# A change to a kernel

A Trainium2 kernel in Tile. Each change is traced through the code before it is run; then its result is given, and at the end why.

## The inputs

From the reference program:

~~~python
kernel_name = 'mk_adj_preln_d4_adj_256_d86bb6'
~~~

The reference program's inputs, by name, type and shape:

~~~text
x: float32 [128, 64, 256]
adj: float32 [64, 64]
L0_gnn_W1: float32 [512, 256]
L0_gnn_b1: float32 [512]
L0_gnn_g1: float32 [512]
L0_gnn_be1: float32 [512]
L0_gnn_W2: float32 [256, 512]
L0_gnn_b2: float32 [256]
L0_gnn_g2: float32 [256]
L0_gnn_be2: float32 [256]
L1_gnn_Wg0: float32 [256, 256]
L1_gnn_bg0: float32 [256]
L1_gnn_Wg1: float32 [256, 256]
L1_gnn_bg1: float32 [256]
L1_gnn_Wih: float32 [4, 1024, 256]
L1_gnn_Whh: float32 [4, 1024, 256]
L1_gnn_bih: float32 [4, 1024]
L1_gnn_bhh: float32 [4, 1024]
L2_gnn_Wqkv: float32 [256, 768]
L2_gnn_Wo: float32 [256, 256]
L3_gnn_W: float32 [256, 768]
~~~

## The kernel

This version passes the check below. Parts that the changes do not touch are left out, as marked.

~~~python
from contextlib import ExitStack
import concourse.bass as bass
import concourse.tile as tile
from concourse import mybir
from concourse.masks import make_identity
from concourse._compat import with_exitstack
F32 = mybir.dt.float32
AF = mybir.ActivationFunctionType
OP = mybir.AluOpType
AX = mybir.AxisListType
P = 128
EPS = 1e-5
# ... lines 13 to 36 left out
):
    nc = tc.nc
    B, T, D = x.shape
    H0 = w1t.shape[1]
    KD = D // P
    KH = H0 // P
    G = 4 * D
    KG = G // P
    SKIP = wih_t.shape[0]
    HEADS = 4
    HD = D // HEADS
    CH = 512
    NJ = CH // P
    NB = CH // T
    NCH = B * T // CH
    SUP = 2
    Q = P // 32
# ... lines 54 to 56 left out
    const = ctx.enter_context(tc.tile_pool(name="const", bufs=1))
    res = ctx.enter_context(tc.tile_pool(name="res", bufs=1))
    small = ctx.enter_context(tc.tile_pool(name="small", bufs=4))
    def pool(name, bufs, side="left"):
        stack = ExitStack()
        return stack.enter_context(tc.tile_pool(name=name, bufs=bufs, side=side,
# ... lines 63 to 70 left out
    def bank(name, tag="ps"):
        return psum[0][0].tile([P, CH], F32, tag=tag, name=name, bufs=psum[0][1][tag])
# ... lines 73 to 78 left out
        nc.gpsimd.tensor_scalar(dst, src, eps, None, op0=OP.add)
# ... lines 80 to 100 left out
        nc.vector.tensor_scalar(rows, an, dinv, None, op0=OP.mult)
# ... lines 102 to 117 left out
        ps = bank(f"idle_{name}")
        for i in range(n):
            nc.tensor.transpose(ps[:, :P], ident, ident)
    def ln_stats(src, name, tiles=range(NJ)):
# ... lines 122 to 141 left out
    def ln_apply(dst, src, mv, rstd, name, tiles=range(NJ), by_pool=False):
# ... lines 143 to 164 left out
        banks = [bank(f"agg{e}_{name}").rearrange("p (k j t) -> p k j t", j=NJ, t=T) for e in range(2)]
# ... lines 166 to 183 left out
    def to_tokens(src, name):
        banks = [bank(f"at{h}_{name}") for h in range(NJ // 2)]
        for j in range(NJ):
            for k in range(KD):
                f = j % 2 * D + k * P
                nc.tensor.transpose(banks[j // 2][:, f : f + P], src(k, j), ident)
        return banks
    dram = ctx.enter_context(tc.tile_pool(name="dram", bufs=4, space=bass.MemoryType.DRAM))
    def put(mid, name, tag="far", bufs=12):
        far = dram.tile([P, Q, CH * KD // Q], F32, tag=tag, name=f"far_{name}", bufs=bufs)
        nc.sync.dma_start(far, mid)
        return far
    def get(dst, far):
        src = far.rearrange("(a t) b n -> b t a n", a=Q)
        for b in range(Q):
            nc.sync.dma_start(dst[b * 32 : (b + 1) * 32], src[b])
    def reorder(dst, far, pairs):
        for i in range(2):
            for e in range(2):
                q = 2 * i + e if pairs else 2 * e + i
                v = far.rearrange("(x y n) (z r) d -> x y n z (r d)", x=2, y=2, r=2)
# ... lines 205 to 214 left out
    def add_squares(dst, base, src):
        for h in range(2):
            q = slice(h * Q // 2, (h + 1) * Q // 2)
            def part(a):
                return a.rearrange("p j (k q c) -> p q (j k) c", k=KD, q=Q)[:, q]
            nc.vector.tensor_add(part(dst), part(base), src[:, q].rearrange("p q (n c) -> p q n c", c=32))
    def bn_steps(stats, bn, pool, name, biased):
        n = stats.shape[1]
        mv = pool.tile([P, n, 2], F32, name=f"mv_{name}")
        sc = pool.tile([P, n], F32, name=f"sc_{name}")
        sh = pool.tile([P, n], F32, name=f"sh_{name}")
        for m in range(n):
            one = slice(m, m + 1)
            nc.vector.bn_aggr(mv[:, m, :], stats[:, m, :, :].rearrange("p c s -> p (c s)"))
            rsqrt(sc[:, one], mv[:, m, 1:2], EPS)
            yield
            if not biased:
                nc.vector.tensor_add(mv[:, m, 0:1], mv[:, m, 0:1], bn[:, 0, one])
            nc.vector.tensor_mul(sc[:, one], sc[:, one], bn[:, 1, one])
            nc.vector.tensor_mul(sh[:, one], mv[:, m, 0:1], sc[:, one])
            nc.vector.tensor_sub(sh[:, one], bn[:, 2, one], sh[:, one])
            if not biased:
                nc.vector.scalar_tensor_tensor(sh[:, one], bn[:, 0, one], sc[:, one], sh[:, one],
                                               op0=OP.mult, op1=OP.add)
            yield sc, sh
    def differences(engine, dst, b11, b12, b21, b22, third=None):
        t1, t2, t3, t4 = dst
        return [lambda: engine.tensor_tensor(t1, b12, b11, OP.subtract),
                lambda: ((third or engine).tensor_tensor(t3, b22, b12, OP.subtract),
                         engine.tensor_tensor(t2, b22, t1, OP.subtract)),
                lambda: engine.tensor_tensor(t4, b21, t2, OP.subtract)]
    GATES = (0, 2, 3, 1)
# ... lines 247 to 254 stand in the diff
    w0, close_w0 = pool("w0", 1)
    l0, close_l0 = pool("l0", 2)
    setup, close_setup = pool("setup", 1, "right")
    w1_sb = w0.tile([P, KD, H0], F32, name="w1_sb")
    st1 = w0.tile([P, KH, NCH, 6], F32, name="st1")
    z1, z1whole, h1, hs, aggs = {}, {}, {}, {}, {}
    xts, shifts = {}, {}
    halves2 = [slice(0, CH // 2), slice(CH // 2, CH)]
    def load0(c):
        if c < NCH:
            xts[c] = l0.tile([P, NJ, D], F32, tag="xt", name=f"xt_{c}", bufs=3)
# ... lines 266 to 268 left out
    def shift0(c, late):
        for mv, rstd in late:
            nmr = small.tile([P, NJ], F32, tag=f"ln_nmr{NJ}", name=f"nmr_a{c}")
            nc.gpsimd.tensor_tensor(nmr, mv[:, :, 0], rstd, OP.mult)
            nc.gpsimd.tensor_scalar(nmr, nmr, -1.0, None, op0=OP.mult)
            shifts[c] = rstd, nmr
    def apply0(c, *tiles):
        if c >= NCH:
            return
        if c not in hs:
            hs[c] = l0.tile([P, NJ, D], F32, tag="h", name=f"h_{c}")
        rstd, nmr = shifts[c]
        for j in tiles:
            nc.scalar.activation(hs[c][:, j, :], xts[c][:, j, :], AF.Relu, bias=nmr[:, j : j + 1],
                                 scale=rstd[:, j : j + 1])
    def aggregate0(c, by_both=True):
        aggs[c] = l0.tile([P, KD, CH], F32, tag="agg", name=f"agg_{c}")
        dst = aggs[c].rearrange("p k (j e t) -> p e (k j) t", e=2, t=T)
        for e, ps in enumerate(aggregate(hs.pop(c), ahat_t, f"a{c}")):
            if by_both and e == 0:
                nc.vector.tensor_copy(dst[:, e], ps)
            else:
                nc.scalar.copy(dst[:, e], ps)
    def new_z1(c):
        lo = res.tile([P, KD, CH], F32, tag=f"r{c}", name=f"z1a_{c}")
        hi = z1b.tile([P, KH - KD, CH], F32, tag=f"z{c}", name=f"z1b_{c}")
# ... lines 295 to 299 left out
    def block1(c, m, agg):
        ps = bank(f"z1_{c}_{m}")
# ... lines 302 to 304 left out
        nc.scalar.copy(z1[c][m], ps)
    class Seven1:
        def __init__(self, c):
            self.c, self.banks = c, {}
            agg = aggs.pop(c)
            b = {(k, j): agg[:, k, halves2[j]] for k in range(KD) for j in range(2)}
            t = l0b.tile([P, KH, CH], F32, tag="h1", name=f"t1_{c}").rearrange("p k n -> p (k n)")
# ... lines 312 to 316 left out
        def product(self, kind, tag):
            first = tag not in self.banks
            if first:
                self.banks[tag] = bank(f"{tag}1_{self.c}")
            for i in range(2):
                if kind in (1, 2, 4):
                    m, k = {1: (0, 0), 2: (0, 1), 4: (1, 1)}[kind]
                    w = w1_sb[:, k, (2 * m + i) * P : (2 * m + i + 1) * P]
                else:
                    w = w1_sums[:, {5: 0, 6: 1, 7: 2, 3: 3}[kind], i * P : (i + 1) * P]
                nc.tensor.matmul(self.banks[tag][:, i * CH // 2 : (i + 1) * CH // 2], w, self.at[kind],
                                 start=first and not i, stop=True, skip_group_check=True)
        def part(self, m, j):
            return z1whole[self.c][m][:, :, halves2[j]]
        def ps(self, tag):
            return self.banks[tag].rearrange("p (i n) -> p i n", i=2)
        def copy(self, m, j, tag):
            nc.scalar.copy(self.part(m, j), self.ps(tag))
# ... lines 335 to 343 left out
        banks = {(c, m): bank(f"z2_{c}_{m}") for c in chunks for m in range(KD)}
# ... lines 345 to 355 left out
    class Seven2:
# ... lines 357 to 370 left out
        def product(self, kind, tag):
            first = tag not in self.banks
            if first:
                self.banks[tag] = bank(f"{tag}2_{self.c}")[:, : CH // 2]
            for k in range(KH // 2):
                if kind in (1, 2, 4):
                    m, i = {1: (0, 0), 2: (0, 1), 4: (1, 1)}[kind]
                    w = w2_sb[:, i * KH // 2 + k, m * P : (m + 1) * P]
                else:
                    w = w2_sums[:, {5: 0, 6: 1, 7: 2, 3: 3}[kind], k, :]
                right = self.at[kind] if hasattr(self, "at") else self.b[{1: (0, 0), 2: (1, 0)}[kind]]
                nc.tensor.matmul(self.banks[tag], w, right[:, k, :], start=first and not k, stop=True,
                                 skip_group_check=True)
        def part(self, m, j):
            return z2[self.c][:, m, halves2[j]]
        def copy(self, m, j, tag):
            nc.scalar.copy(self.part(m, j), self.banks[tag])
# ... lines 388 to 391 left out
    with tc.manual_schedule(engines={mybir.EngineType.PE, mybir.EngineType.DVE,
# ... lines 393 to 404 left out
        for c in range(2):
            hs[c] = l0.tile([P, NJ, D], F32, tag="h", name=f"h_{c}")
# ... lines 407 to 411 left out
        parts = [range(2 * i, 2 * i + 2) for i in range(2)]
# ... lines 413 to 415 left out
        an = setup.tile([P, P], F32, name="an")
# ... lines 417 to 434 left out
        for m in range(KH):
            if 2 * m == KH:
                aggregate0(1)
                hs[2] = l0.tile([P, NJ, D], F32, tag="h", name="h_2")
# ... lines 439 to 458 left out
    with tc.manual_schedule(engines={mybir.EngineType.PE, mybir.EngineType.DVE,
# ... lines 460 to 464 left out
        for _ in range(NJ):
# ... lines 466 to 485 left out
        more = sums_of(w2_sums, w2_sb.rearrange("p (i k) (m f) -> p i m k f", i=2, m=KD))
        for c in range(2, NCH - 1):
# ... lines 488 to 519 left out
            if c > 6 and more:
                more.pop(0)()
            if z:
                stats1(c - 1, 2, 3)
            a.product(6, "X")
            a.copy(0, 1, "X")
            apply0(c + 2, 3)
            a.product(3, "Y")
# ... lines 528 to 530 left out
        agg = aggs.pop(c)
        for m in range(KH):
            if not m:
                a.product(7, "X")
                a.add(1, 1, "X")
                stats1(c - 1, 0, 1)
            if m == 1:
                a.product(4, "X")
                a.copy(1, 0, "X")
# ... lines 540 to 544 left out
            else:
                sc1, sh1 = next(steps1)
# ... lines 547 to 551 left out
            next(steps1)
        sc1, sh1 = next(steps1)
# ... lines 554 to 556 left out
    with tc.manual_schedule(engines={mybir.EngineType.PE}):
        banks = product2([0, 1], True)
        close_l0()
        stage, close_stage = pool("stage", 1)
        wqkv_sb = stage.tile([P, KD, 3 * D], F32, name="wqkv_sb")
        wo_sb = stage.tile([P, KD, D], F32, name="wo_sb")
        bg0_sb = stage.tile([P, D], F32, name="bg0_sb")
        bg1_sb = const.tile([P, D], F32, name="bg1_sb")
        wg1_st = stage.tile([P, KD, D], F32, name="wg1_st")
        nc.sync.dma_start(wqkv_sb, wqkv.rearrange("(k p) f -> p k f", p=P))
        nc.sync.dma_start(wo_sb, wo.rearrange("(k p) f -> p k f", p=P))
# ... lines 568 to 570 left out
        wt = stage.tile([P, 3 * KD, D], F32, name="wt")
        c1 = stage.tile([P, KD, P], F32, name="c1")
        def weight_transposes(blocks):
            for f in blocks:
                ps = bank(f"wt_{f}")
                for k in range(KD):
# ... lines 577 to 582 stand in the diff
                nc.tensor.matmul(ps[:, :P], bg0_sb[:, m * P : (m + 1) * P], adjt_bd, start=True,
                                 stop=True)
# ... lines 585 to 618 stand in the diff
        sevens = {c: Seven2(c) for c in range(2, NCH - 1)}
# ... lines 620 to 628 stand in the diff
                for f in a.sums:
                    f()
                for m in range(KD):
                    result2(0, m, banks[0, m])
            if b:
                b.relu(0)
            if z:
                z.product(7, "X")
# ... lines 637 to 639 left out
            a.product(1, "X")
            a.copy(0, 0, "X")
            if z:
                z.stats(0)
            a.product(5, "Y")
            a.copy(1, 1, "Y")
# ... lines 646 to 651 left out
            if z:
                z.product(4, "X")
                z.copy(1, 0, "X")
# ... lines 655 to 659 left out
                z.stats(1)
            a.product(6, "X")
            a.copy(0, 1, "X")
            if b:
                b.sums[1]()
            else:
# ... lines 666 to 673 stand in the diff
                b.sums[2]()
            if c in (3, 4):
                for m in range(KD):
                    stats2(c - 3, m)
        weight_transposes(range(2))
        a.product(7, "X")
# ... lines 680 to 682 left out
        a.product(4, "X")
        a.copy(1, 0, "X")
        a.stats(1)
    tc.no_sync_barrier()
    with tc.manual_schedule(engines={mybir.EngineType.PE}):
        c = NCH - 1
        banks = product2([c], False)
        for m in range(KD):
            nc.vector.bn_stats(st2[:, m, c, :], banks[c, m])
            nc.scalar.copy(z2[c][:, m, :], banks[c, m])
        *_, (sc2, sh2) = bn_steps(st2, bn2_sb, const, "bn2", False)
# ... lines 694 to 699 left out
    w1, close_w1 = pool("w1", 1)
    l1, close_l1 = pool("l1", 2)
    l1r, close_l1r = pool("l1r", 2, "right")
    wg0_sb = w1.tile([P, KD, D], F32, name="wg0_sb")
    wg1_sb = w1.tile([P, KD, D], F32, name="wg1_sb")
    nc.sync.dma_start(wg0_sb, wg0.rearrange("(k p) f -> p k f", p=P))
    nc.sync.dma_start(wg1_sb, wg1.rearrange("(k p) f -> p k f", p=P))
    bias = const.tile([P, SKIP, KG], F32, name="bias")
# ... lines 708 to 717 stand in the diff
        for _ in range(min(n, len(coming))):
            p, q = coming.pop(0)
            wsets[p, q] = w1.tile([P, 15, P], F32, tag="wset", name=f"wset_{p}_{q}", bufs=6)
            nc.sync.dma_start(wsets[p, q], wfar[p, q])
    hTs = {}
    def scaled(y, c, m):
        one = slice(m, m + 1)
        if c == 0 and not m or c == 1:
            nc.scalar.activation(y[:, m, :], z2[c][:, m, :], AF.Identity, bias=sh2[:, one],
                                 scale=sc2[:, one])
        else:
            nc.vector.tensor_scalar(y[:, m, :], z2[c][:, m, :], sc2[:, one], sh2[:, one],
                                    op0=OP.mult, op1=OP.add)
    def conv_tile(c):
        t = l1.tile([P, KD * CH], F32, tag="cv", name=f"cv_{c}", bufs=2)
        return t.rearrange("p (k n) -> p k n", k=KD), t.rearrange("p (j d) -> p j d", d=D)
    def by_batch(agg):
        return agg.rearrange("p k (j e t) -> p e (k j) t", e=2, t=T)
    def product_v(c, agg):
        banks = [bank(f"v1_{c}_{m}") for m in range(KD)]
# ... lines 738 to 742 left out
    def bounded(v, banks):
        for m in range(KD):
            nc.vector.tensor_tensor(v[:, m, :].rearrange("p (j n) -> p j n", n=P),
                                    banks[m].rearrange("p (j n) -> p j n", n=P),
                                    nc1[:, m, None, :].to_broadcast([P, NJ, P]), OP.max)
    def product_u(c, v):
        banks = [bank(f"u1_{c}_{t}").rearrange("p (j d) -> p j d", d=D) for t in range(NJ // 2)]
# ... lines 750 to 754 left out
    def biased(u, banks):
        for t, ps in enumerate(banks):
            nc.vector.tensor_add(u[:, 2 * t : 2 * t + 2, :], ps, c2[:, None, :].to_broadcast([P, 2, D]))
    def to_hT(c, e, ps):
        hT = hTs[c // SUP].rearrange("p k (t i j e) -> p i e k j t", i=SUP, j=NJ, e=2)[:, c % SUP]
        for k in range(KD):
            nc.scalar.activation(hT[:, e, k], ps.rearrange("p (k j) t -> p k j t", k=KD)[:, k], AF.Relu)
    def first_convolutions(c):
# ... lines 763 to 767 left out
        banks = to_tokens(lambda k, j: y[:, k, j * P : (j + 1) * P], f"b{c}")
        yield
        xs[c] = res.tile([P, NJ, D], F32, tag=f"r{c}", name=f"xs_{c}")
        parts, stats = [range(2 * i, 2 * i + 2) for i in range(2)], []
        for i, ps in enumerate(banks):
            t = slice(2 * i, 2 * i + 2)
            nc.vector.tensor_add(xs[c][:, t, :], xt[:, t, :], ps.rearrange("p (j d) -> p j d", d=D))
            stats.append(ln_stats(xs[c], f"b{c}{i}", parts[i]))
            if not i:
                yield
        for i, part in enumerate(parts):
            ln_apply(h, xs[c], *stats[i], f"b{c}{i}", part)
            yield
        for e, ps in enumerate(aggregate(h, adjt_bd, f"b{c}")):
            if e:
                nc.scalar.copy(by_batch(y)[:, e], ps)
            else:
                nc.vector.tensor_copy(by_batch(y)[:, e], ps)
        yield
        v = early[:, SUP + c]
        bounded(v, product_v(c, y))
        yield
        biased(h, product_u(c, v))
        yield
        for e, ps in enumerate(aggregate(h, adjt_bd, f"c{c}")):
            to_hT(c, e, ps)
        yield
    def convolutions(c):
# ... lines 796 to 798 left out
        mid = res.tile([P, Q, CH * KD // Q], F32, tag=f"r{c}", name=f"ym_{c}")
# ... lines 800 to 803 left out
        far = put(mid, f"y{c}")
        dst = y.rearrange("p k (q n) -> p (k q) n", q=2)
        get(dst, far)
        xs[c] = res.tile([P, NJ, D], F32, tag=f"r{c}", name=f"xs_{c}")
        nc.sync.dma_start(xs[c], xr[c])
        yield
        add_squares(xs[c], xs[c], dst)
        yield
        stats = ln_stats(xs[c], f"b{c}")
        yield
        yield from apply_halves(h, xs[c], stats, f"b{c}")
        banks = aggregate(h, adjt_bd, f"b{c}")
        yield
        for e, ps in enumerate(banks):
            nc.vector.tensor_copy(by_batch(y)[:, e], ps)
        yield
        banks = product_v(c, y)
        yield
        bounded(y, banks)
        yield
        banks = product_u(c, y)
        yield
        biased(h, banks)
        yield
        banks = aggregate(h, adjt_bd, f"c{c}")
        yield
        for e, ps in enumerate(banks):
# ... lines 831 to 837 stand in the diff
        m = n // 2
        bs = bias[:, p - 1, :]
        odd = nw % 2
        inner = nb // 2 if odd else nb
        def cols(s):
            return slice(s, s + (nw - 1) * p + 1, p)
        def tokens(k, s, j):
            v = hv[:, k, cols(s), :]
            if odd:
                return v[:, :, j * inner : (j + 1) * inner]
            return v[:, j * nw // 2 : (j + 1) * nw // 2, :]
        def folded(t):
            return t.rearrange("p (a b) -> p a b", b=inner)
        def columns_of(t):
            return t.rearrange("p (j a b) -> p j a b", j=2, b=inner)
        def natural(t):
            if odd:
                return t.rearrange("p a (j b) -> p j a b", j=2)
# ... lines 856 to 863 stand in the diff
            nc.scalar.activation(gate(q, c, part), src, AF.Tanh if q == 2 else AF.Sigmoid,
                                 bias=bs[:, q * KD + c : q * KD + c + 1])
        halves = [slice(0, m), slice(m, n)]
        every = slice(0, n)
        def new_state(s, c, part):
            if s < p - 1:
                nc.vector.tensor_mul(hn[:, c, part], gate(3, c, part), gate(2, c, part))
            elif part == every:
                nc.vector.tensor_mul(natural(hv[:, c, cols(s), :]), columns_of(gate(3, c)),
                                     columns_of(gate(2, c)))
            else:
                j = halves.index(part)
                nc.vector.tensor_mul(tokens(c, s, j), folded(gate(3, c, part)),
                                     folded(gate(2, c, part)))
        def operands_x(s):
            t = l1.tile([P, 7 * (T // 3) * NB], F32, tag="xd", name=f"xd_{name}_{s}", bufs=2)
            t = [folded(t[:, i * m : (i + 1) * m]) for i in range(7 if odd else 4)]
            b = {(k, j): tokens(k, s, j) for k in range(KD) for j in range(2)}
            for f in differences(nc.gpsimd, t[:4], b[0, 0], b[0, 1], b[1, 0], b[1, 1]):
                f()
            o = dict(zip((5, 6, 7, 4), t))
            for i, (kind, kj) in enumerate(((1, (0, 0)), (2, (1, 0)), (3, (1, 1)))):
                if odd:
# ... lines 887 to 902 stand in the diff
            for q in qs:
                for c in range(KD):
                    nc.scalar.activation(
                        columns_of(gate(q, c)),
                        natural(banks[q, c][:, :n].rearrange("p (w b) -> p w b", b=nb)),
                        AF.Tanh if q == 2 else AF.Sigmoid, bias=bs[:, q * KD + c : q * KD + c + 1])
# ... lines 909 to 943 stand in the diff
                self.banks, self.of = {}, {1: "x", 6: "x", 7: "x", 4: "x", 5: "y", 2: "z", 3: "z"}
            def psum(self, kind):
                return self.banks[self.of[kind]][:, m:n] if kind == 3 else self.banks[self.of[kind]][:, :m]
            def product(self, kind, parts="xh"):
                tag = self.of[kind]
                for part in parts:
                    first = tag not in self.banks
                    if first:
                        self.banks[tag] = bank(f"{tag}{self.q}_{name}_{self.s}", tag)
                    i = "xh".index(part)
                    nc.tensor.matmul(folded(self.psum(kind)), wsets[p, self.q][:, BLOCKS[kind][i], :],
                                     (ox[self.s] if part == "x" else oh)[kind], start=first,
                                     stop=(part == "h"), skip_group_check=True)
            def copy(self, kind):
                nc.scalar.copy(gate(self.q, kind // 5, halves[kind // 5]), self.psum(kind))
            def add(self, dst, a, kind):
                nc.vector.tensor_add(gate(self.q, *dst), gate(self.q, *a), self.psum(kind))
            def c11(self):
                self.add((0, halves[0]), (0, halves[0]), 2)
            def u4(self):
                self.add((0, halves[1]), (1, halves[1]), 6)
            def c12(self):
                self.add((0, halves[1]), (0, halves[1]), 3)
            def c22(self):
                self.add((1, halves[1]), (1, halves[1]), 7)
            def act(self, part):
                if part == 0:
                    act(self.q, 0, every, gate(self.q, 0))
                elif part == 1:
                    act(self.q, 1, halves[1], gate(self.q, 1, halves[1]))
                else:
                    act(self.q, 1, halves[0], self.psum(4))
        def each(us, *fs):
            for f in fs:
                for u in us:
                    f(u)
        def pe(kind, parts="xh"):
# ... lines 981 to 987 stand in the diff
            last = s == p - 1
            B = [Unit(q, s) for q in (1, 3)]
            if not last:
                ox[s + 1] = operands_x(s + 1)
            each(A, pe(5, "h"), do("copy", 5), pe(1), do("copy", 1), pe(3, "h"), pe(6, "x"), pe(6, "h"),
                 pe(2, "h"), do("u4"), do("c11"), do("c12"))
            each(B, pe(5), do("copy", 5))
            each(A, do("act", 0), pe(7), do("c22"), do("act", 1))
            each(B[:1], pe(3), pe(2))
            each(A, pe(4), do("act", 2))
            if last:
                load_sets(2)
            nc.gpsimd.tensor_mul(gates[:, 0, :, :n], gates[:, 0, :, :n], gates[:, 2, :, :n])
            each(B[1:], pe(3), pe(2))
            each(B, pe(1), do("copy", 1))
            yield
            each(B, pe(6))
            A = [] if last else [Unit(q, s + 1) for q in (0, 2)]
            each(A, pe(5, "x"))
            def cell(c, part):
                nc.vector.tensor_mul(cells[:, c, part], cells[:, c, part], gate(1, c, part))
                nc.vector.tensor_add(cells[:, c, part], cells[:, c, part], gate(0, c, part))
                nc.scalar.activation(gate(2, c, part), cells[:, c, part], AF.Tanh)
            if last:
# ... lines 1012 to 1015 left out
                cell(0, every)
            else:
                for u in B:
                    each([u], do("u4"), do("c11"), do("c12"), do("act", 0))
                cell(0, every)
                each(B, pe(7), do("c22"))
            each(B, do("act", 1))
            each(A[:1], pe(3, "x"), pe(2, "x"))
            new_state(s, 0, every)
            if not last:
                dh[0]()
            each(A[1:], pe(3, "x"), pe(2, "x"))
            each(B, pe(4))
            B[0].act(2)
            cell(1, halves[1])
            B[1].act(2)
            cell(1, halves[0])
            new_state(s, 1, halves[1])
            if not last:
                dh[1]()
            new_state(s, 1, halves[0])
            if last:
                load_sets(2)
            else:
                dh[2]()
            yield
    def residual(c, hT):
        i = c % SUP
        mid = l1r.tile([P, Q, CH * KD // Q], F32, tag="g", name=f"hm_{c}", bufs=3)
        for k in range(KD):
            for e in range(2):
                nc.vector.transpose(
                    mid.rearrange("p (e h) (j k c) -> p k e j h c", e=2, j=NJ, k=KD)[:, k, e],
                    hT[:, k, :].rearrange("p (h t i j e) -> p i e j h t", h=Q // 2, i=SUP, j=NJ,
                                          e=2)[:, i, e])
        far = put(mid, f"h{c}")
        yield
        dst = hT[:, i, :].rearrange("p (q n) -> p q n", q=Q)
        get(dst, far)
# ... lines 1055 to 1075 stand in the diff
    def step(f):
        steps[f.__name__] = f
    def norm(c, l):
        st[c, "n" + l] = ln_stats(xs[c], f"n{l}_{c}")
    def apply(c, l, h):
        st[c, "h" + l] = h
        ln_apply(h, xs[c], *st.pop((c, "n" + l)), f"n{l}_{c}")
# ... lines 1083 to 1086 left out
    def to_pairs(c):
        far = put(xs[c], f"n{c}")
        yield
        reorder(xs[c], far, True)
        yield
    def ahead(c):
        yield from to_pairs(c)
        stats = ln_stats(xs[c], f"n2_{c}")
        yield
        h = l1r.tile([P, NJ, D], F32, tag="g", name=f"h2_{c}", bufs=3)
        yield from apply_halves(h, xs[c], stats, f"n2_{c}")
        mid = l1r.tile([P, Q, CH * KD // Q], F32, tag="g", name=f"nm_{c}", bufs=3)
        channel_squares(mid, h)
        far2[c] = put(mid, f"n2{c}", tag=f"n2{c}", bufs=1)
        yield
    def load2(c, hT):
# ... lines 1103 to 1113 stand in the diff
    tc.no_sync_barrier()
    with tc.manual_schedule(engines={mybir.EngineType.PE, mybir.EngineType.DVE, mybir.EngineType.Pool,
                                     mybir.EngineType.SP}):
        new_hT(0)
        early = l1.tile([P, 4, KD, CH], F32, tag="gates", name="early", bufs=1)
        convs = {c: (convolutions if c >= SUP else first_convolutions)(c) for c in range(NCH)}
        aheads = {c: ahead(c) for c in range(NCH - SUP)}
        for n, i in enumerate(START):
            if n == 5:
                nc.vector.tensor_add(c2, c2_ps[:, :D], bg1_sb)
                nc.vector.tensor_add(bias, bias, bias2)
            for at, fill, name in ((6, 16, "d"), (9, 6, "e"), (10, 6, "f")):
                if n == at:
                    keep_busy(fill, name)
            next(convs[i])
# ... lines 1129 to 1132 left out
    with tc.manual_schedule(engines={mybir.EngineType.PE, mybir.EngineType.DVE, mybir.EngineType.Pool,
                                     mybir.EngineType.Activation, mybir.EngineType.SP}):
        last = NCH // SUP - 1
        for sc in range(last + 1):
            todo = {}
            def units(places, unit):
                for n in places:
                    todo.setdefault(n, []).append(unit)
            if sc > 1:
                units(LATE[:2], aheads[sc * SUP - 3])
            if sc < last:
                for i in range(SUP):
                    units((CONV if sc else FIRST)[i], convs[(sc + 1) * SUP + i])
                new_hT(sc + 1)
            if sc:
                for i in range(SUP):
                    units(RESIDUAL[i], residual((sc - 1) * SUP + i, hTs[sc - 1]))
            else:
                units([0], convs[1])
            if sc > 1:
                units(LATE[2:], aheads[sc * SUP - 3])
            if sc:
# ... lines 1155 to 1161 stand in the diff
                if sc == last and n in IDLE:
                    keep_busy(IDLE[n], f"l{n}")
                if sc == last and n == 8:
                    new_hT(sc + 1)
                    for c in range(SUP):
                        load2(c, hTs[sc + 1][:, c, :].rearrange("p (q n) -> p q n", q=Q))
            assert not todo
    close_l1()
    close_w1()
# ... lines 1171 to 1176 stand in the diff
        for t in pairs:
            ps = bank(f"v_{name}_{t}").rearrange("p (j d) -> p j d", d=D)
            for i in range(2):
                j = 2 * t + i
                for k in range(KD):
                    nc.tensor.matmul(ps[:, i, :], hT[:, k, j, :], w[:, k, first : first + D], start=(k == 0),
                                     stop=(k == KD - 1))
            nc.scalar.copy(dst[:, 2 * t : 2 * t + 2, :], ps)
    def project_t(m, hT, w, name):
        ps = bank(f"p{m}_{name}")
# ... lines 1187 to 1190 left out
    def shifted(s, n, name):
        mx = small.tile([P, n], F32, tag=f"mx{n}", name=f"mx_{name}")
        nc.vector.tensor_reduce(mx, s, AX.X, OP.max)
        nc.gpsimd.tensor_tensor(s, s, mx[:, :, None].to_broadcast([P, n, T]), OP.subtract)
    def sums(s, n, name):
        sm = small.tile([P, n], F32, tag=f"sm{n}", name=f"sm_{name}")
        nc.vector.tensor_reduce(sm, s, AX.X, OP.add)
        return sm
    def divided(s, sm, n, name):
        rs = small.tile([P, n], F32, tag=f"rs{n}", name=f"rs_{name}")
        nc.vector.reciprocal(rs, sm)
        nc.vector.tensor_mul(s, s, rs[:, :, None].to_broadcast([P, n, T]))
    def transposed(dst, src, n, name):
        for b in range(0, n, NJ):
            w = min(n - b, NJ)
            ps = bank(f"tr_{name}_{b}")
            for i in range(w):
                nc.tensor.transpose(
                    ps[:, i * P : (i + 1) * P],
                    src[:, 2 * (b + i) : 2 * (b + i) + 2, :].rearrange("p r t -> p (r t)"), ident)
            d = dst[:, b : b + w, :].rearrange("p j n -> p (j n)")
            nc.scalar.copy(d, ps[:, : w * P])
    def columns(j, e):
        b = (j // 2 * 2 + e) * 2 + j % 2
        return slice(b * T, (b + 1) * T)
# ... lines 1216 to 1219 left out
    for l in "23":
# ... lines 1221 to 1223 left out
        steps["chan" + l] = lambda c, l=l: transposes(
            c, l, l2.tile([P, KD, CH], F32, tag="hT", name=f"hT{l}_{c}", bufs=1))
    steps["load2"] = lambda c: load2(
        c, l2.tile([P, Q, CH * KD // Q], F32, tag="hT2", name=f"hT2_{c}"))
    @step
    def q2(c):
        st[c, "q2"] = q = l2.tile([P, KD, CH], F32, tag="q", name=f"q2_{c}")
        hT = st[c, "hT2"]
        nc.scalar.copy(q[:, 0, :], project_t(0, hT, wqk_sb, f"q2_{c}"))
        st[c, "q2b"] = project_t(1, hT, wqk_sb, f"q2_{c}")
# ... lines 1234 to 1245 left out
        ps = bank(f"s2_{c}")[:, : NJ * T].rearrange("p (j t) -> p j t", t=T)
# ... lines 1247 to 1270 left out
        ps = [bank(f"o2_{c}_{r}").rearrange("p (h d) -> p h d", d=D) for r in range(2)]
# ... lines 1272 to 1300 left out
        ps = project_t(KD * k + m, st[c, "hT3"], w3_sb, f"{'qk'[k]}3_{c}")
# ... lines 1302 to 1311 left out
        l3.append(pool.tile([P, 2, 4, P], F32, tag="ws", name="ws3", bufs=1))
        a = w3_sb[:, :, : 2 * D].rearrange("p k (i m f) -> p k m i f", i=2, m=KD)
        d = l3[1].rearrange("p i s f -> p s i f")
        for dst, x, y, op in ((0, a[:, 0, 1], a[:, 1, 1], OP.add), (1, d[:, 0], a[:, 0, 0], OP.subtract),
                              (2, a[:, 0, 0], a[:, 0, 1], OP.subtract),
                              (3, a[:, 1, 0], d[:, 1], OP.subtract)):
# ... lines 1318 to 1328 left out
        first = (c, tag) not in st
# ... lines 1330 to 1393 left out
        ps = [bank(f"s3_{c}_{r}").rearrange("p (t m j k) -> p t m j k", m=KD, j=2, k=T)
              for r in range(2)]
# ... lines 1396 to 1409 left out
        s, sv, ps = scores(c)
# ... lines 1411 to 1434 left out
        for hd in range(HEADS):
# ... lines 1436 to 1443 left out
        ps = [bank(f"o3_{c}_{r}").rearrange("p (t d) -> p t d", d=D) for r in range(2)]
# ... lines 1445 to 1450 left out
        for r, ps in enumerate(st.pop((c, "o3"))):
# ... lines 1452 to 1461 left out
    def halves(f):
# ... lines 1463 to 1486 left out
        ps = bank(f"tr_3{t}_{c}")
# ... lines 1488 to 1553 left out
def kernel(**inputs):
# ... lines 1555 to 1582 left out
    for name, v in device.items():
        v = np.ascontiguousarray(v)
        arrays[f"in_{name}_dram"] = v
        args.append(nc.dram_tensor(f"in_{name}_dram", v.shape, mybir.dt.from_np(v.dtype),
                                   kind="ExternalInput").ap())
# ... lines 1588 to 1592 left out
~~~

## The check

Each version is built for the chip and then run in the instruction-level simulator with its race detector on. The run must end, and the outputs must be finite and agree with the reference within bounds. A version can fail by a data race, a semaphore race, a deadlock, NaN or inf, wrong values, a read of memory that it has not written, or a refusal by the build. The simulator fills memory that was never written with NaN and refuses most reads of bytes that still belong to an earlier tile. Tile gives a tile its slot at its first write; tiles of one tag take their slots in the order in which the code first writes them, while other ready work may be reordered; a deadlock over slots is found when the kernel is built.

## Change 1, to the kernel above

~~~diff
--- before.py
+++ after.py
@@ -247,8 +247,6 @@
     wfar = {}
     st2 = const.tile([P, KD, NCH, 6], F32, name="st2")
     z2 = {}
-    wqk_sb = const.tile([P, KD, D], F32, name="wqk_sb")
-    wvo_sb = const.tile([P, KD, D], F32, name="wvo_sb")
     nc1 = const.tile([P, KD, P], F32, name="nc1")
     c2 = const.tile([P, D], F32, name="c2")
     z1b, close_z1b = pool("z1b", 1)
@@ -577,6 +575,8 @@
                     nc.tensor.transpose(ps[:, k * P : (k + 1) * P],
                                         wqkv_sb[:, k, f * P : (f + 1) * P], ident)
                 nc.vector.tensor_copy(wt[:, f, :], ps[:, :D])
+        products = [wqkv_sb[:, :, i * D : (i + 1) * D] for i in range(2)]
+        products_far = dram.tile([P, KD, 2 * D], F32, tag="wqv", name="wqv_far", bufs=1)
         def weight_products():
             for m in range(KD):
                 ps = bank(f"c1_{m}")
@@ -585,34 +585,47 @@
                 nc.scalar.copy(c1[:, m, :], ps[:, :P])
                 nc.scalar.mul(nc1[:, m, :], ps[:, :P], -1.0)
             for a in range(KD):
-                for dst, lhs, rhs in ((wqk_sb, 0, wt[:, KD : 2 * KD, :]), (wvo_sb, 2 * KD, wo_sb)):
+                for dst, lhs, rhs in ((products[0], 0, wt[:, KD : 2 * KD, :]),
+                                      (products[1], 2 * KD, wo_sb)):
                     ps = bank(f"wp_{a}_{lhs}")
                     for f in range(KD):
                         nc.tensor.matmul(ps[:, :D], wt[:, lhs + f, a * P : (a + 1) * P],
                                          rhs[:, f, :], start=(f == 0), stop=(f == KD - 1))
                     nc.scalar.copy(dst[:, a, :], ps[:, :D])
+            nc.sync.dma_start(products_far, wqkv_sb[:, :, : 2 * D])
             ps = bank("c2")
             for k in range(KD):
                 nc.tensor.matmul(ps[:, :D], c1[:, k, :], wg1_st[:, k, :], start=(k == 0),
                                  stop=(k == KD - 1))
             return ps
-        def weight_sums(p, q):
-            w = stage.tile([P, 16, P], F32, tag="ws", name=f"ws_{p}_{q}", bufs=2)
-            for i, src in enumerate((wih_t, whh_t)):
+        def weight_sums(p, *sources):
+            n = len(sources)
+            name = "_".join(f"{p}{q}" for _, q in sources)
+            w = stage.tile([P, 16, P], F32, tag="ws", name=f"ws_{name}", bufs=2)
+            for i, (src, q) in enumerate(sources):
                 nc.sync.dma_start(
                     w[:, 8 * i : 8 * i + 4, :].rearrange("p (k c) f -> p k (c f)", k=KD),
                     src[p - 1].rearrange("(k p) f -> p k f", p=P)[:, :, q * D : (q + 1) * D])
             yield
-            v = w.rearrange("p (i b) f -> p i b f", i=2)
+            v = w.rearrange("p (i b) f -> p i b f", i=2)[:, :n]
             for dst, a, b, op in ((4, 1, 3, OP.add), (5, 4, 0, OP.subtract), (6, 0, 1, OP.subtract),
                                   (7, 2, 5, OP.subtract)):
                 nc.gpsimd.tensor_tensor(v[:, :, dst], v[:, :, a], v[:, :, b], op)
-            far = dram.tile([P, 15, P], F32, tag=f"ws{p}{q}", name=f"wfar_{p}_{q}", bufs=1)
-            nc.sync.dma_start(far[:, :9], w[:, :9])
-            nc.sync.dma_start(far[:, 9:], w[:, 10:])
-            wfar[p, q] = far
+            if p == 1:
+                for i, (_, q) in enumerate(sources):
+                    far = dram.tile([P, 7, P], F32, tag=f"ws{p}{q}", name=f"wfar_{p}_{q}", bufs=1)
+                    nc.sync.dma_start(far[:, :1], w[:, 8 * i : 8 * i + 1])
+                    nc.sync.dma_start(far[:, 1:], w[:, 8 * i + 2 : 8 * i + 8])
+                    wfar[p, q] = far
+            else:
+                far = dram.tile([P, 15, P], F32, tag=f"ws{p}{q}", name=f"wfar_{p}_{q}", bufs=1)
+                nc.sync.dma_start(far[:, :9], w[:, :9])
+                nc.sync.dma_start(far[:, 9:], w[:, 10:])
+                wfar[p, q] = far
             yield
-        wanted = [(p, q) for p in range(2, SKIP + 1) for q in GATES]
+        wanted = [(p, (wih_t, q), (whh_t, q)) for p in range(2, SKIP + 1) for q in GATES]
+        wanted[6:6] = [(1, (wih_t, GATES[0]), (wih_t, GATES[1]))]
+        wanted[7:7] = [(1, (wih_t, GATES[2]))]
     tc.no_sync_barrier()
     with tc.manual_schedule(engines={mybir.EngineType.PE, mybir.EngineType.DVE,
                                      mybir.EngineType.Activation, mybir.EngineType.Pool}):
@@ -620,9 +633,9 @@
         sevens[2].relu(2, 3, 0, 1)
         for c in range(2, NCH - 1):
             a, b, z = sevens[c], sevens.get(c + 1), sevens.get(c - 1)
-            weights = weight_sums(*wanted.pop(0)) if wanted else None
-            if weights:
-                next(weights)
+            weights = [weight_sums(*wanted.pop(0)) for _ in range(1 + (len(wanted) == 7)) if wanted]
+            for w in weights:
+                next(w)
             a.product(2, "Z")
             if c == 2:
                 a.begin()
@@ -666,8 +679,8 @@
                 new_h1(c + 1)
                 for k in range(KH):
                     relu2(c + 1, k)
-            if weights:
-                next(weights)
+            for w in weights:
+                next(w)
             a.product(3, "Y")
             a.add(0, 1, "Y")
             if b:
@@ -708,10 +721,9 @@
     bias2 = const.tile([P, SKIP, KG], F32, name="bias2")
     nc.sync.dma_start(bias, bih)
     nc.sync.dma_start(bias2, bhh)
-    wih1 = w1.tile([P, KD, 3, D], F32, name="wih1")
+    wih1 = w1.tile([P, 3, 7, P], F32, name="wih1")
     for i, q in enumerate(GATES[:3]):
-        nc.sync.dma_start(wih1[:, :, i, :],
-                          wih_t[0].rearrange("(k p) f -> p k f", p=P)[:, :, q * D : (q + 1) * D])
+        nc.sync.dma_start(wih1[:, i], wfar[1, q])
     coming = [(p, q) for _ in range(NCH // SUP) for p in range(2, SKIP + 1) for q in GATES]
     wsets = {}
     def load_sets(n):
@@ -831,7 +843,7 @@
             to_hT(c, e, ps)
             yield
     BLOCKS = {1: (0, 8), 2: (2, 9), 3: (7, 14), 4: (3, 10), 5: (4, 11), 6: (5, 12), 7: (6, 13)}
-    def lstm(p, hv, sets, name):
+    def lstm(p, hv, name):
         nb = hv.shape[3]
         nw = hv.shape[2] // p
         n = nb * nw
@@ -856,8 +868,8 @@
             return t.rearrange("p (j a) b -> p j a b", j=2)
         gates = l1.tile([P, 4, KD, CH], F32, tag="gates", name=f"gates_{name}", bufs=1)
         cells = l1.tile([P, KD, CH], F32, tag="cell", name=f"cell_{name}", bufs=1)
-        hn = None if p == 1 else l1.tile([P, KD, CH], F32, tag="hs", name=f"hs_{name}", bufs=1)
-        hd = None if p == 1 else l1.tile([P, 4, CH // 2], F32, tag="hd", name=f"hd_{name}", bufs=1)
+        hn = l1.tile([P, KD, CH], F32, tag="hs", name=f"hs_{name}", bufs=1)
+        hd = l1.tile([P, 4, CH // 2], F32, tag="hd", name=f"hd_{name}", bufs=1)
         def gate(q, c, part=slice(0, n)):
             return gates[:, q, c, part]
         def act(q, c, part, src):
@@ -887,16 +899,11 @@
                     nc.gpsimd.tensor_copy(t[4 + i], b[kj])
                 o[kind] = t[4 + i] if odd else b[kj]
             return o
-        if p > 1:
-            b = {(k, j): hn[:, k, halves[j]] for k in range(KD) for j in range(2)}
-            dh = differences(nc.vector, [hd[:, i, :m] for i in range(4)], b[0, 0], b[0, 1], b[1, 0], b[1, 1])
-            oh = {i: folded(a) for i, a in {1: b[0, 0], 2: b[1, 0], 3: b[1, 1], 4: hd[:, 3, :m],
-                                            5: hd[:, 0, :m], 6: hd[:, 1, :m], 7: hd[:, 2, :m]}.items()}
-            ox = {1: operands_x(1)}
-        def block(q, c, k):
-            if p == 1:
-                return wih1[:, k, GATES.index(q), c * P : (c + 1) * P]
-            return wsets[p, q][:, 2 * k + c, :]
+        b = {(k, j): hn[:, k, halves[j]] for k in range(KD) for j in range(2)}
+        dh = differences(nc.vector, [hd[:, i, :m] for i in range(4)], b[0, 0], b[0, 1], b[1, 0], b[1, 1])
+        oh = {i: folded(a) for i, a in {1: b[0, 0], 2: b[1, 0], 3: b[1, 1], 4: hd[:, 3, :m],
+                                        5: hd[:, 0, :m], 6: hd[:, 1, :m], 7: hd[:, 2, :m]}.items()}
+        ox = {1: operands_x(1)}
         banks = {(q, c): bank(f"g{q}_{name}_{c}", tag) for q, tag in ((0, "y"), (2, "z"), (3, "x"))
                  for c in range(KD)}
         def first_acts(*qs):
@@ -909,35 +916,23 @@
         def first_cell(c):
             nc.vector.tensor_mul(cells[:, c, :n], gate(0, c), gate(2, c))
             nc.scalar.activation(gate(2, c), cells[:, c, :n], AF.Tanh)
-        for i, w in enumerate(sets):
-            products = [(q, c, k) for q in GATES[:3] for c in range(KD) for k in range(KD)]
-            if p > 1:
-                products.sort(key=lambda o: o[2])
-            for at, (q, c, k) in enumerate(products):
-                if i == len(sets) - 1 and at == (8 if p == 1 else 6):
-                    if p == 1:
-                        first_acts(0, 2)
-                        first_cell(0)
-                        first_cell(1)
-                    yield
-                nc.tensor.matmul(
-                    banks[q, c][:, :n].rearrange("p (w b) -> p w b", b=nb)[:, w, :], block(q, c, k),
-                    hv[:, k, w.start * p : (w.stop - 1) * p + 1 : (w.step or 1) * p, :],
-                    start=(k == 0), stop=(k == KD - 1))
-        if p == 1:
-            first_acts(3)
-        else:
-            first_acts(0, 2)
-            first_cell(0)
-            first_acts(3)
-            first_cell(1)
+        products = [(q, c, k) for k in range(KD) for q in GATES[:3] for c in range(KD)]
+        for at, (q, c, k) in enumerate(products):
+            if at == 6:
+                yield
+            nc.tensor.matmul(
+                banks[q, c][:, :n].rearrange("p (w b) -> p w b", b=nb), wsets[p, q][:, 2 * k + c, :],
+                hv[:, k, : (nw - 1) * p + 1 : p, :], start=(k == 0), stop=(k == KD - 1))
+        first_acts(0, 2)
+        first_cell(0)
+        first_acts(3)
+        first_cell(1)
         for c in range(KD):
             new_state(0, c, every)
-            if p > 1 and not c:
+            if not c:
                 dh[0]()
-        if p > 1:
-            dh[1]()
-            dh[2]()
+        dh[1]()
+        dh[2]()
         class Unit:
             def __init__(self, q, s):
                 self.q, self.s = q, s
@@ -981,7 +976,7 @@
             return lambda u: u.product(kind, parts)
         def do(f, *a):
             return lambda u: getattr(u, f)(*a)
-        A = [Unit(q, 1) for q in (0, 2)] if p > 1 else []
+        A = [Unit(q, 1) for q in (0, 2)]
         each(A, pe(5, "x"), pe(3, "x"), pe(2, "x"))
         yield
         for s in range(1, p):
@@ -1055,21 +1050,103 @@
         yield
         add_squares(xs[c], xs[c], dst)
         yield
+    KINDS1 = {1: 0, 2: 1, 4: 2, 5: 3, 6: 4, 7: 5, 3: 6}
+    def single(b, m, name, yields):
+        wide = b[0, 0].shape[1:]
+        gates = l1.tile([P, 4, KD, CH], F32, tag="gates", name=f"gates_{name}", bufs=1)
+        cells = l1.tile([P, KD, CH], F32, tag="cell", name=f"cell_{name}", bufs=1)
+        more = l1.tile([P, KD, CH], F32, tag="hs", name=f"hs_{name}", bufs=1)
+        bs = bias[:, 0, :]
+        def folded(a):
+            return a.rearrange("p (a b) -> p a b", b=wide[1]) if len(wide) > 1 else a
+        def at(g, c, j):
+            return (more if j else cells)[:, c, :m] if g == 2 else gates[:, 2 * g + j, c, :m]
+        t = []
+        for i in range(4 * m // (2 * CH)):
+            part = l1.tile([P, 7 * (T // 3) * NB], F32, tag="xd", name=f"xd_{name}_{i}", bufs=2)
+            t += [folded(part[:, a : a + m]) for a in range(0, 2 * CH, m)]
+        for f in differences(nc.gpsimd, t, b[0, 0], b[0, 1], b[1, 0], b[1, 1]):
+            f()
+        right = {1: b[0, 0], 2: b[1, 0], 3: b[1, 1], 4: t[3], 5: t[0], 6: t[1], 7: t[2]}
+        ys, xs_ = [[bank(f"{n}_{name}_{g}", tag) for g, tag in enumerate(tags)]
+                   for n, tags in (("y1", "yyz"), ("x1", "zxx"))]
+        def ps(g, kind):
+            return (ys if kind in (2, 5, 3) else xs_)[g][:, :m]
+        def product(kind):
+            for g in range(3):
+                nc.tensor.matmul(folded(ps(g, kind)), wih1[:, g, KINDS1[kind], :], right[kind],
+                                 start=kind in (2, 5, 1), stop=True, skip_group_check=True)
+        def act(g, c, j, src=None):
+            q = GATES[g]
+            nc.scalar.activation(at(g, c, j), at(g, c, j) if src is None else src,
+                                 AF.Tanh if q == 2 else AF.Sigmoid,
+                                 bias=bs[:, q * KD + c : q * KD + c + 1])
+        def cell(engine, c, j):
+            engine.tensor_tensor(at(0, c, j), at(0, c, j), at(1, c, j), OP.mult)
+        def tanh(c, j):
+            nc.scalar.activation(at(0, c, j), at(0, c, j), AF.Tanh)
+        def state(c, j):
+            nc.vector.tensor_mul(b[c, j], folded(at(2, c, j)), folded(at(0, c, j)))
+        product(2)
+        product(1)
+        for g in range(3):
+                nc.vector.tensor_add(at(g, 0, 0), ps(g, 1), ps(g, 2))
+        if 0 in yields:
+            yield
+        product(5)
+        for g in range(3):
+            nc.scalar.copy(at(g, 1, 1), ps(g, 5))
+        act(0, 0, 0)
+        act(1, 0, 0)
+        cell(nc.gpsimd, 0, 0)
+        act(2, 0, 0)
+        product(6)
+        tanh(0, 0)
+        if 1 in yields:
+            yield
+        product(3)
+        for g in range(3):
+            nc.vector.tensor_add(at(g, 0, 1), ps(g, 6), ps(g, 3))
+        act(0, 0, 1)
+        act(1, 0, 1)
+        cell(nc.gpsimd, 0, 1)
+        act(2, 0, 1)
+        state(0, 0)
+        product(7)
+        for g in range(3):
+            nc.vector.tensor_add(at(g, 1, 1), at(g, 1, 1), ps(g, 7))
+        tanh(0, 1)
+        act(0, 1, 1)
+        act(1, 1, 1)
+        if 2 in yields:
+            yield
+        state(0, 1)
+        cell(nc.vector, 1, 1)
+        act(2, 1, 1)
+        product(4)
+        tanh(1, 1)
+        act(0, 1, 0, ps(0, 4))
+        act(1, 1, 0, ps(1, 4))
+        cell(nc.vector, 1, 0)
+        act(2, 1, 0, ps(2, 4))
+        tanh(1, 0)
+        state(1, 1)
+        state(1, 0)
+        if 3 in yields:
+            yield
     def lstms(sc, hT):
         hv = hT.rearrange("p k (t b) -> p k t b", t=T)
-        for p in range(1, SKIP + 1):
-            if p > 1:
-                parts = [hv]
-            elif sc:
-                parts = [hv[:, :, i * T // 2 : (i + 1) * T // 2, :] for i in range(2)]
-            else:
-                parts = [hv[:, :, :, i * NB : (i + 1) * NB] for i in range(SUP)]
-            nw = parts[0].shape[2] // p
-            sets = [slice(0, nw)]
-            if p == 2 and sc:
-                sets = [slice(0, nw // 2), slice(nw // 2, nw)]
-            for i, part in enumerate(parts):
-                yield from lstm(p, part, sets, f"{sc}_{p}_{i}")
+        def views(part):
+            return {(k, j): part(hv[:, k, j * T // 2 : (j + 1) * T // 2, :]) for k in range(KD)
+                    for j in range(2)}
+        if sc:
+            yield from single(views(lambda a: a.rearrange("p t b -> p (t b)")), CH, f"{sc}_1", range(4))
+        else:
+            for i in range(SUP):
+                yield from single(views(lambda a: a[:, :, i * NB : (i + 1) * NB]), CH // 2, f"{sc}_1_{i}",
+                                  (1, 3))
+        for p in range(2, SKIP + 1):
+            yield from lstm(p, hv, f"{sc}_{p}")
     def new_hT(sc):
         hTs[sc] = l1r.tile([P, KD, SUP * CH], F32, tag="hT", name=f"hT_{sc}")
     st, steps = {}, {}
@@ -1103,11 +1180,11 @@
         get(hT, far2[c])
         st[c, "hT2"] = hT.rearrange("p a (k n) -> p k a n", k=KD)
     RESIDUAL = (0, 2, 3), (1, 3, 5)
-    CONV = (1, 2, 3, 3, 4, 4, 5, 6, 7, 8, 9, 10, 10), (3, 5, 6, 7, 8, 11, 12, 13, 14, 15, 16, 17, 18, 20)
-    BEGUN = 20
+    CONV = (4, 4, 5, 6, 7, 8, 9, 10, 10), (4, 6, 7, 8, 9, 11, 12, 13, 14, 15, 16, 17, 18, 20)
+    BEGUN = 13, 15, 16, 17, 18
     FIRST = (0, 2, 3, 4, 4, 5, 6, 7, 8, 9, 10, 11, 12, 12), (3, 6, 7, 8, 8, 13, 14, 15, 16, 17, 18, 19, 20, 20)
     AHEAD = (4, 5, 10, 12, 14, 18), (6, 7, 21)
-    LATE = 1, 1, 3
+    LATE = 4, 5, 6
     IDLE = {5: 4, 7: 18, 9: 10, 13: 14, 15: 8}
     FINAL = (4, 5, 10, 12, 12, 14), (6, 7, 11, 14, 14, 16)
     START = (0, 1, 0, 0, 0, 1, 0, 1, 1, 0, 0, 1, 1, 0, 1)
@@ -1155,7 +1232,7 @@
                 for i in range(SUP):
                     units((FINAL if sc == last else AHEAD)[i], aheads[(sc - 1) * SUP + i])
             if sc + 1 < last:
-                units([BEGUN], convs[(sc + 2) * SUP])
+                units(BEGUN, convs[(sc + 2) * SUP])
             for n, _ in enumerate(lstms(sc, hTs[sc])):
                 for u in todo.pop(n, ()):
                     next(u)
@@ -1171,6 +1248,9 @@
     banks_of("psum2", ps=8)
     w2p, close_w2 = pool("w2", 1)
     l2, close_l2 = pool("l2", 2)
+    wqv_sb = w2p.tile([P, KD, 2 * D], F32, name="wqv_sb")
+    nc.sync.dma_start(wqv_sb, products_far)
+    wqk_sb, wvo_sb = wqv_sb[:, :, :D], wqv_sb[:, :, D:]
     w3_sb = w2p.tile([P, KD, 3 * D], F32, name="w3_sb")
     nc.sync.dma_start(w3_sb, w3.rearrange("(k p) f -> p k f", p=P))
     def project_v(dst, hT, w, first, name, pairs=range(NJ // 2)):
~~~

### Trace

1. Hunks in order.
- `wqk_sb` and `wvo_sb` leave `const`.
- `products` become column views of `wqkv_sb`. `products_far` is a new DRAM tile, tag "wqv".
- `weight_products` writes into those views and sends columns 0 to 2D to DRAM.
- `weight_sums` takes a list of sources. For p = 1 it writes a seven-block `wfar`. `wanted` gains two entries.
- The loop over c may run two generators in one trip.
- `wih1` becomes `[P, 3, 7, P]`, loaded from `wfar[1, q]`.
- `lstm` loses its p = 1 paths and `sets`.
- `single` is new: tags gates, cell, hs and xd, PSUM tags y, z and x, and in-place writes of hT.
- `CONV`, `BEGUN` and `LATE` move.
- `wqv_sb` in `w2p` reloads the products.

2. Does overwriting `wqkv_sb` destroy a source still needed? The transposes read `wqkv_sb[:, k, f * P : (f + 1) * P]` into `wt`. The products read `wt[:, lhs + f, ...]` with lhs 0 and 2·KD, plus `wt[:, KD : 2 * KD, :]`, so they use all six blocks of `wt`, each of which must already have been produced by a transpose. `nc.scalar.copy(dst[:, a, :], ps[:, :D])` follows the transposes that read the columns of `wqkv_sb` it overwrites, since Tile tracks the write-after-read. The call site of `weight_products` is left out. The copies for a = 0 and 1 fill both k rows of both halves before `nc.sync.dma_start(products_far, ...)`, and the reload has the same shape, `[P, KD, 2 * D]`.

3. Are the seven blocks in the right order? In w, raw blocks 0 to 3 are k·2+c, and 4 to 7 are the sums. `far[:, :1]` takes block 0 and `far[:, 1:]` takes blocks 2 to 7, giving 0,2,3,4,5,6,7. `BLOCKS` names x-blocks 0,2,7,3,4,5,6 for kinds 1 to 7. In the packed order these sit at 0,1,6,2,3,4,5, which is `KINDS1`. For the single-source entry, `[:, :n]` with n = 1 restricts the sums to written blocks, and i = 0 reads only blocks 0 to 7.

4. Does `wanted` empty in time? The place lists reach n = 21, so 22 yields are expected. `lstm` gives 2 + 2(p−1): 4, 6 and 8 for p = 2, 3, 4, or 18 in all, and `single` adds 4, so SKIP = 4. `wanted` is then 12 + 2 = 14. One is popped per trip until the length is 7, the eighth trip (c = 9). That trip pops two, and five more trips follow, ending at c = 14. This needs NCH = 16, which the earlier twelve entries also allow. At c = 9 two "ws" tiles are live with bufs = 2. Both final DMAs precede the second yield, so c = 10 gets its slot. All of `wfar[1, q]` for q in 0, 2, 3 is made by c = 9.

5. Do the generator place counts agree? `convolutions` shows 1 + 1 + 1 yields, then those of `apply_halves`, then agg, copy, v, bounded, u, biased and agg (7), and two from `to_hT`. With two halves that is 14. `BEGUN` (5) plus `CONV[0]` (9) is 14, as 1 + 13 was before, and `CONV[1]` keeps 14. The begun part ends with `apply_halves`, before the first bank. At n = 4 the even convolution takes its banks and drains them in the same tick. The pairs 5/6, 7/8 and 9/10 follow, and the odd one starts its banks at 11. The "cv" slot of the even one is free after n = 10 (sc > 0) or 12 (sc = 0), before 13. `LATE` still has three entries. Its h2 and nm come at 4 and 6, after hm tiles at 0 and 1, so three "g" slots rotate without a cycle.

6. Space beside `w1`: `wih1` was 2·3·256·4 = 6144 bytes and is now 3·7·128·4 = 10752, up 4608. `const` loses 2·2048 = 4096. Net growth is 512 bytes. Several `const` and `small` tiles are left out, so the total cannot be formed. `w2p` gains 4096 against the same loss in `const`.

7. `single` shapes. For sc > 0, m = 512, so `4 * m // (2 * CH)` = 2 parts and slices at 0 and 512 each, four operands. For sc = 0, m = 256, one part and slices at 0, 256, 512 and 768. A part holds 7·21·8 = 1176 columns, above 1024. At sc = 0 the second `single` reads chunk 1, whose last `to_hT` runs at n = 0. The second `single` starts after n = 1.

8. PSUM groups in `single`. `ys` takes y, y, z and `xs_` takes z, x, x. First writes come in the order product(2), then product(1), matching the order of `bank` calls within tag z. `start` is set for kinds 2, 5 and 1. The `xs_` bank goes P1, +P6, +P7, +P4. The `ys` bank goes P2, is restarted with P5, then +P3. Product(5) restarts only after the first additions have read P2, by tile dependence. The Winograd sums are right: C11 = P1+P2, C12 = (P1+P6)+(P5+P3), C22 = P5+(P1+P6+P7).

9. In-place states. `state(0, 0)` overwrites `b[0, 0]`, read by product(1) and the Pool differences, both earlier. `state(1, 1)` follows product(3), and `state(1, 0)` follows product(2). `b[0, 1]` is read only by the differences. The order holds.

10. Are the new operands legal for their engine? The lines are `nc.vector.tensor_add(at(g, 0, 0), ps(g, 1), ps(g, 2))` and `nc.vector.tensor_add(at(g, 0, 1), ps(g, 6), ps(g, 3))`. `ps(g, 1)` is `xs_[g][:, :m]` and `ps(g, 2)` is `ys[g][:, :m]`, and both come from `bank(...)`, which allocates from `psum`. Both inputs of one Vector instruction are therefore PSUM tensors, for g = 0, 1, 2 and in both shapes. The Trainium skill's PSUM page states that a VectorE instruction may take at most one tensor input from PSUM, and that given two, the chip reads the second as zeros without an error. The exception there covers pointer scalars and match pairs, and neither applies. The additions of `self.add` in `Unit` pair an SBUF gate with one PSUM input, and `Unit` first copies P1 and P5 out by `nc.scalar.copy`. No line here copies P1 or P2 to SBUF before the add. If the instruction were accepted with the chip's behaviour, C11 would become P1 alone and C12 would become P1+P6, giving finite wrong gates.

11. Other accesses in `single`. `cell(nc.gpsimd, ...)` uses `at`, which is SBUF, so Pool touches no PSUM. `act(0, 1, 0, ps(0, 4))` is a ScalarE read of one PSUM bank, which is allowed.

12. Weighing. Packing, place counts, slots and in-place order close. The 512-byte growth is a lesser doubt. The two-PSUM additions are issued on every schedule, and are met when the instruction is built. A refusal by the build is the likeliest form. Wrong values come next, if the second operand reads as zeros. A pass remains possible if neither the builder nor the simulator applies the rule. The forecast is a build refusal.

Verdict before the run: the build refuses it (chance of passing: 17 in 100).

### Result

The version was refused by the build.

~~~text
AssertionError: tensor_tensor: in0 and in1 cannot both be in PSUM; an instruction reads at most one non-scalar input from PSUM (copy one to SBUF first)
  line 1670, in kernel: kernel_body(tc, *args)
  line 1236, in kernel_body: for n, _ in enumerate(lstms(sc, hTs[sc])):
  line 1146, in lstms: yield from single(views(lambda a: a[:, :, i * NB : (i + 1) * NB]), CH // 2, f"{sc}_1_{i}",
  line 1093, in single: nc.vector.tensor_add(at(g, 0, 0), ps(g, 1), ps(g, 2))
~~~

## Trying a fix

Step 10 found this. The message's `in0` and `in1` are `ps(g, 1)` and `ps(g, 2)` at line 1093. The addition of `ps(g, 6)` and `ps(g, 3)` has the same slip. `nc.scalar.copy` now puts one product of each pair in its SBUF destination first.

~~~diff
--- before.py
+++ after.py
@@ -1091,5 +1091,6 @@
         product(1)
         for g in range(3):
-                nc.vector.tensor_add(at(g, 0, 0), ps(g, 1), ps(g, 2))
+            nc.scalar.copy(at(g, 0, 0), ps(g, 2))
+            nc.vector.tensor_add(at(g, 0, 0), at(g, 0, 0), ps(g, 1))
         if 0 in yields:
             yield
@@ -1107,5 +1108,6 @@
         product(3)
         for g in range(3):
-            nc.vector.tensor_add(at(g, 0, 1), ps(g, 6), ps(g, 3))
+            nc.scalar.copy(at(g, 0, 1), ps(g, 3))
+            nc.vector.tensor_add(at(g, 0, 1), at(g, 0, 1), ps(g, 6))
         act(0, 0, 1)
         act(1, 0, 1)
~~~

Each addition now has one PSUM input, and its in-place SBUF input is ordered after the copy. `product(5)` waits for the copy of P2, and `product(7)` for the read of P1+P6. No tile is added and no first write changes its order within a tag. The refusal came before `w2p` was built, so the 512-byte growth, left-out bank counts or a later fault may still show. A pass is more likely than not. Chance of passing: 72 in 100.

The patched version passed the check.

The run confirms that the build accepts both additions and that no later fault shows in the check; the patched version was not run on a chip. The patch cures the fault. The passing run tests both hunks together, and the refusal had reached only the first addition. The direct PSUM-to-PSUM sum is given up: six ScalarE copies come in per `single`, and each addition now waits for one. The printed lines of `single` show no further place to mend.

## Why change 1 failed

The rule that decides the case is that a Vector instruction takes at most one tensor input from PSUM. The message states it, and so does the Trainium skill's PSUM page. Before the change, p = 1 summed inside its banks by matmul accumulation and ScalarE read them in `first_acts`. `Unit` copied a product to its SBUF gate before adding another, so no addition had two banks as inputs.

On a chip. The build refuses this version, so no program exists and nothing reaches a chip.

The trace in hindsight. The forecast was right, and step 10, which decided it, holds: it traced both inputs back to `bank(...)` and found the second pair as well.

The counts hold when recounted: 4 + 18 = 22 yields, 14 `wanted` entries with the double pop at c = 9, 5 + 9 = 14 convolution places, and 4608 − 4096 = 512 bytes.

Step 2 left the call of `weight_products` unseen, step 5 took two yields from the unprinted `apply_halves`, and step 6 could not form the total. The patched version passed with these parts unchanged, which settles them for the check.

To carry over. When a rewrite combines matmul results directly, trace the tensor inputs of each Vector instruction, an add or any other outside the match pairs, back to their allocation: at most one may lie in PSUM, whichever banks they use.
